# A change to a kernel

A Trainium2 kernel in raw Bass. Each change is traced through the code before it is run; then its result is given, and at the end why.

## The inputs

From the reference program:

~~~python
kernel_name = 'mk_macaron_d2_jaxref_r8_3252b5'
~~~

The reference program's inputs, by name, type and shape:

~~~text
L0_attn_x: float32 [16, 256, 128]
L0_attn_w_qkv: float32 [384, 128]
L0_attn_w_gated: float32 [128, 128]
L0_attn_w_proj: float32 [128, 128]
L0_attn_gn_weight: float32 [128]
L0_attn_gn_bias: float32 [128]
L0_ffn_rW1: float32 [128, 512]
L0_ffn_rb1: float32 [512]
L0_ffn_rW2: float32 [512, 512]
L0_ffn_rb2: float32 [512]
L0_ffn_rW3: float32 [512, 8]
L0_ffn_rb3: float32 [8]
L0_ffn_eW1: float32 [8, 128, 512]
L0_ffn_eb1: float32 [8, 512]
L0_ffn_eW2: float32 [8, 512, 128]
L0_ffn_eb2: float32 [8, 128]
L1_attn_w_qkv: float32 [384, 128]
L1_attn_w_proj: float32 [128, 128]
L1_attn_b_proj: float32 [128]
L1_ffn_wq: float32 [128, 128]
L1_ffn_wk: float32 [128, 128]
L1_ffn_wv: float32 [128, 128]
L1_ffn_wp: float32 [128, 128]
L1_ffn_wo: float32 [128, 128]
L1_ffn_ln1_g: float32 [128]
L1_ffn_ln1_b: float32 [128]
L1_ffn_ln2_g: float32 [128]
L1_ffn_ln2_b: float32 [128]
L1_ffn_sel_w: float32 [128, 32]
L1_ffn_keys: float32 [32, 128, 128]
L1_ffn_values: float32 [32, 128, 128]
~~~

## The kernel

This version passes the check below. Parts that the changes do not touch are left out, as marked.

~~~python
from contextlib import ExitStack
import numpy as np
import concourse.bass as bass
from concourse import mybir
F32 = mybir.dt.float32
F32R = mybir.dt.float32r
BF16 = mybir.dt.bfloat16
U32 = mybir.dt.uint32
ALU = mybir.AluOpType
ACT = mybir.ActivationFunctionType
AX = mybir.AxisListType
P = 128
B, T, C = 16, 256, 128
TT = T // P
H, HD = 16, 8
QUAD = 4
# ... lines 17 to 21 left out
ROWS = 96
# ... lines 23 to 27 left out
        self.psum, self.filled, self.emptied, self.per, self.banks = psum, filled, emptied, per, banks
    def nth(self, item, k):
        return item[0] * self.per + k + 1
    def bank(self, item, k):
        return self.psum[:, (item[1] * self.per + k) % self.banks, :]
# ... lines 33 to 42 left out
    def sb(self, name, shape, dt=F32):
        return self.ctx.enter_context(self.nc.sbuf_tensor(f"{self.tag}_{name}", shape, dt))
# ... lines 45 to 61 left out
def is_first(s, at=0):
    return isinstance(s, int) and s == at
def within(s, first, last):
    return not isinstance(s, int) or first <= s <= last
def before(item, n=1):
# ... lines 67 to 69 left out
def routed_ffn(nc, tag, x_sb, k, w):
    G, GT, NB = B // 2, 4, 2
    S = E0 * CAP
    SW, NW = 2 * CAP, E0 // 2
    W = GT * P
    x_g = x_sb[:, :, :].rearrange("p (g t) c -> p g t c", t=GT)
    with ExitStack() as ctx:
# ... lines 77 to 82 left out
        xt = a.sb("xt", [P, W])
# ... lines 84 to 277 left out
        def _(act):
# ... lines 279 to 288 left out
            def take_x(it):
                act.wait_ge(ra.filled, ra.nth(it, 0))
                nc.scalar.activation(xt_hi[:, :], ra.bank(it, 0), ACT.Copy)
                nc.scalar.activation(xt[:, :], ra.bank(it, 0), ACT.Copy).then_inc(ra.emptied, 1)
# ... lines 293 to 298 left out
            def step(it, inner=False):
# ... lines 300 to 306 left out
                if e:
                    act.wait_ge(ea.filled, ea.nth(e, 0))
                    nc.scalar.activation(xd[:, :, 0, :], ea.bank(e, 0)[:, 0:S].rearrange("p (e s) -> p e s", e=E0),
                                         ACT.Copy).then_inc(ea.emptied, 1)
# ... lines 311 to 330 left out
                if e:
                    act.wait_ge(ea.filled, ea.nth(e, 6))
                    nc.scalar.activation(eos[0:SW, 0, :, :].rearrange("p v c -> p (v c)"), ea.bank(e, 6)[0:SW, :],
                                         ACT.Copy).then_inc(ea.emptied, 1)
                    for t in (0, 2):
                        act.wait_ge(ea.filled, ea.nth(e, 7 + t // 2))
                        nc.scalar.activation(gts[0:SW, t, :, :].rearrange("p v c -> p (v c)"),
                                             ea.bank(e, 7 + t // 2)[0:SW, :], ACT.Copy).then_inc(ea.emptied, 1)
# ... lines 339 to 347 left out
            if w.load is not None:
                for hi, full in ((w.rw1_hi[:, :], w.rw1[:, :]), (w.rw2_hi[:, :, :], w.rw2[:, :, :])):
                    nc.scalar.activation(hi, full, ACT.Copy).then_inc(w.router_hi_ready, 1)
            steps(act, 0, G, step, lead=1, trail=2)
        @block.vector
        def _(dve):
# ... lines 354 to 364 left out
            def ln_apply(it):
                i = it[0]
                dve.wait_ge(ln_rstd, i + 1)
                for t in range(GT):
                    nc.vector.tensor_scalar(xn[:, it[1], t, :], x_g[:, i, t, :], mv[:, t, 0:1], rstd[:, t:t + 1],
                                            ALU.subtract, ALU.mult).then_inc(xn_ready, 1)
# ... lines 371 to 389 left out
            def softmax_divide(it):
# ... lines 391 to 398 left out
                nc.vector.tensor_tensor(sc[:, :, :], ex[:, :, :], den[:, :].unsqueeze(2).to_broadcast([P, GT, E0]),
                                        ALU.mult).then_inc(sc_ready, 1)
# ... lines 401 to 458 left out
            def residual(it):
                dve.wait_ge(ev.filled, ev.nth(it, 9))
                xs = x_g[:, it[0], :, :].rearrange("p t c -> p (t c)")
                nc.vector.scalar_tensor_tensor(xs, ev.bank(it, 9), 0.5, xs, ALU.mult, ALU.add)\
                    .then_inc(ev.emptied, 1)
            def step(it, inner=False):
# ... lines 465 to 467 left out
                if is_first(it[0]):
                    ln_measure(it)
                    ln_apply(it)
                    nc.vector.memset(eos[64:ROWS, :, :, :].rearrange("p b v c -> p (b v c)"), 0.0).then_inc(padded, 1)
                    nc.vector.memset(gts[64:ROWS, :, :, :].rearrange("p t v c -> p (t v c)"), 0.0).then_inc(padded, 1)
                    dve.wait_ge(w.router_loaded, w.router_count)
                    if w.load is not None:
                        for n, (lo, full, hi) in enumerate(((w.rw1_lo[:, :], w.rw1[:, :], w.rw1_hi[:, :]),
# ... lines 476 to 518 left out
                if is_first(it[0]):
# ... lines 520 to 525 left out
        def _(pool):
# ... lines 527 to 531 left out
            def weigh(it):
                pool.wait_ge(d_ready, it[0] + 1)
                nc.gpsimd.tensor_tensor(g[:, it[1], :, :], d[:, it[1], :, :],
                                        sc[:, :, :].rearrange("p t e -> p (t e)").unsqueeze(2)
                                        .to_broadcast([P, GT * E0, CAP]), ALU.mult).then_inc(g_ready, 1)
            def rest_of_x(it):
                pool.wait_ge(ra.emptied, ra.done(it, 0))
                nc.gpsimd.tensor_tensor(xt_lo[:, :], xt[:, :], xt_hi[:, :], ALU.subtract).then_inc(xt_ready, 1)
# ... lines 540 to 544 left out
            def step(it, inner=False):
                s = it[0]
                if is_first(s):
# ... lines 548 to 563 left out
        self.psum, self.filled, self.emptied, self.banks = psum, filled, emptied, banks
# ... lines 565 to 576 left out
    def bank(self, it, name):
        return self.psum[:, self._place(it, name)[1] % self.banks, :]
    def done(self, it, name):
        return self.nth(it, name) + self.banks
class Pipeline:
# ... lines 582 to 589 left out
    def attend(it):
        return before(it, 2) if within(it[0], 2, B + 1) else None
    @staticmethod
    def finish(it):
        return before(it, 3) if within(it[0], 3, B + 2) else None
    @staticmethod
    def run(eng, step):
        steps(eng, 0, Pipeline.LAST, step, lead=3, trail=3)
def heads_of(v):
    def at(vm, par, t):
        whole = vm[:, par, t, :, :]
        return bass.AP(whole.tensor, whole.offset, [list(whole.ap[0]), [C + HD, QUAD], [QUAD * HD, H // QUAD], [1, HD]])
    return at(*v)
STACKED = 16 * 2 * len(RUNS)
def slots_of(part, run, each, n):
    return bass.AP(part.tensor, part.offset, [[each, run], [H * n, HD], [1, H * n]])
def stack_parts(sp, parts, scratch, qs, ks, parts_ready, bounced, stacked, passed, sr):
    def step(it, inner=False):
        i, par = it
        if not is_first(i):
# ... lines 610 to 614 left out
        if not is_first(i) and not is_first(i, 1):
            sp.wait_ge(sr.filled, (i - 1) * H)
            sp.sem_inc(passed, 1)
        sp.wait_ge(bounced, i * 16 + 16)
        for first, run in RUNS:
            for dst, which, part, each in ((qs, 0, QSLOT[first], 0), (ks, 1, 0, 2 * P * T)):
                slots = slots_of(scratch[par, 2 * part + which], run, each, T)
                sp.dma_start(dst[first * HD:(first + run) * HD, par, :, :].rearrange("s h t -> s (h t)"), slots)\
                    .then_inc(stacked, 16)
    steps(sp, 0, B - 1, step, lead=2, trail=2)
    sp.wait_ge(stacked, B * STACKED)
def retention(nc, tag, x_sb, k, io):
    x_b = x_sb[:, :, :].rearrange("p (b t) c -> p b t c", t=TT)
    AB = 4
    LAG = 2
    with ExitStack() as ctx:
        a = Pool_(nc, ctx, tag)
        w0, wp = a.sb("w0", [P, 6, C]), a.sb("wp", [P, C])
        rope, decay, group = a.sb("rope", [P, 4, T]), a.sb("decay", [P, H, T + P]), a.sb("group", [P, P])
        gnw, gnb = a.sb("gnw", [P, 1]), a.sb("gnb", [P, 1])
        stats, mv = a.sb("stats", [P, TT, 6]), a.sb("mv", [P, TT, 2])
        veps, rstd = a.sb("veps", [P, TT]), a.sb("rstd", [P, TT])
        xn = a.sb("xn", [P, TT, C])
        xt = a.sb("xt", [P, T])
        qp, kp = a.sb("qp", [P, 2, T]), a.sb("kp", [P, 2, T])
        qk, rest = a.sb("qk", [P, 2, T]), a.sb("rest", [P, 2, T])
        parts = a.sb("parts", [P, 2, 3, 2, T], BF16)
        qs, ks = k.qs, k.ks
        scratch = nc.dram_tensor(f"{tag}_scratch", (2, 6, P, T), BF16, kind="Internal").ap()
        vm = a.sb("vm", [P, 2, TT, QUAD, C])
# ... lines 645 to 651 stand in the diff
        yn = a.sb("yn", [P, T])
        gated = a.sb("gated", [P, T])
# ... lines 654 to 660 stand in the diff
         y_veps, y_rstd, ga_ready, nb_ready, yn_ready, gated_ready, x_done, passed, decay_loaded) = [a.sem(n) for n in (
             "loaded", "vm_zero", "ln_stats", "ln_aggr", "ln_veps", "ln_rstd", "xn_ready", "qp_turned", "kp_turned",
             "qk_ready", "part1", "rest1", "part2", "parts_ready", "bounced", "stacked", "eg1", "eg2", "one_ready", "silu_ready",
             "av_done", "y_stats", "y_aggr", "dm_ready", "qv_ready", "y_veps", "y_rstd", "ga_ready", "nb_ready",
             "yn_ready", "gated_ready", "x_done", "passed",
# ... lines 666 to 669 left out
        def _(sp):
            for dst, src in ((w0[:, :, :], io["w0"].rearrange("p (n c) -> p n c", c=C)), (rope[:, :, :], io["rope"]),
# ... lines 672 to 674 left out
            sp.dma_start(decay[:, :, :], io["decay"]).then_inc(decay_loaded, 16)
            stack_parts(sp, parts, scratch, qs, ks, parts_ready, bounced, stacked, passed, sr)
        @block.tensor
        def _(pe):
            def fill(it, name):
                pe.wait_ge(desk.emptied, desk.nth(it, name))
                return desk.bank(it, name)
            def attend_scores(it, n):
                h = (n % QUAD) * QUAD + n // QUAD
                pe.wait_ge(sr.emptied, sr.nth(it, n))
                out = sr.bank(it, n)
                nc.tensor.matmul(out[:, 0:T], ks[:, it[1], h, 0:P], qs[:, it[1], h, :], start=True, stop=True)
                nc.tensor.matmul(out[:, T:T + P], ks[:, it[1], h, P:T], qs[:, it[1], h, P:T], start=True,
                                 stop=True).then_inc(sr.filled, 1)
            def attend_values(it, n):
# ... lines 690 to 702 stand in the diff
                if n == 2 and prep:
                    out = fill(it, "v")
                    for t in range(TT):
# ... lines 706 to 742 stand in the diff
                    pe.wait_ge(stacked, b[0] * STACKED + STACKED)
                    if not is_first(b[0]) and not is_first(b[0], 1):
                        pe.wait_ge(yn_ready, b[0] - 1)
                for n in range(H):
# ... lines 747 to 757 stand in the diff
        def _(act):
            act.sem_inc(desk.emptied, 2)
            def taken(it, name):
                act.wait_ge(desk.filled, desk.nth(it, name))
# ... lines 762 to 770 stand in the diff
                        act.wait_ge(vm_zero, 1)
                    for t in range(TT):
                        last = nc.scalar.activation(
# ... lines 774 to 779 stand in the diff
                if prep:
                    bank = taken(it, "g")
                    if not is_first(prep[0]):
                        act.wait_ge(silu_ready, prep[0])
                    nc.scalar.activation(gate[:, :], bank[:, 0:T], ACT.Copy)
                    nc.scalar.activation(eg[:, :], bank[:, 0:T], ACT.Exp, scale=-1.0).then_inc(desk.emptied, 1)
                if end:
                    bank = taken(it, "o")
                    if not is_first(end[0]):
                        act.wait_ge(x_done, end[0])
                    nc.scalar.activation(ob[:, :, :].rearrange("p t c -> p (t c)"), bank[:, 0:T], ACT.Copy)\
                        .then_inc(desk.emptied, 1)
                if new:
                    bank = taken(it, "xt")
                    nc.scalar.activation(xt[:, :], bank[:, 0:T], ACT.Copy).then_inc(desk.emptied, 1)
                    for name, dst in (("q", qp), ("k", kp)):
                        bank = taken(it, name)
                        if not is_first(new[0]):
                            act.wait_ge(qk_ready, new[0] * 2)
                        nc.scalar.activation(dst[:, :, :].rearrange("p u t -> p (u t)"), bank, ACT.Copy)\
                            .then_inc(desk.emptied, 1)
            Pipeline.run(act, step)
        @block.vector
        def _(dve):
            dve.sem_inc(sr.emptied, AB)
            nc.vector.memset(one[:, :], 1.0).then_inc(one_ready, 1)
            def turn(it, new, name):
                src, turned, u = (qp, qp_turned, 0) if name == "q" else (kp, kp_turned, 2)
                dve.wait_ge(desk.emptied, desk.done(it, name))
                nc.vector.tensor_tensor(src[:, :, :], src[:, :, :], rope[:, u:u + 2, :], ALU.mult).then_inc(turned, 1)
            def small(it, n):
# ... lines 811 to 828 stand in the diff
                        nc.vector.scalar_tensor_tensor(nb[:, :], mean[:, :], ga[:, 0:1], gnb[:, :], ALU.mult,
                                                       ALU.subtract).then_inc(nb_ready, 1)
                        dve.wait_ge(nb_ready, b + 1)
                        nc.vector.tensor_scalar(yn[:, :], y_ps[:, par, 0:T], ga[:, 0:1], nb[:, 0:1], ALU.mult,
                                                ALU.subtract).then_inc(yn_ready, 1)
                        dve.wait_ge(yn_ready, b + 1)
                        dve.wait_ge(silu_ready, b + 1)
                        nc.vector.tensor_tensor(gated[:, :], yn[:, :], silu[:, par, :], ALU.mult)\
                            .then_inc(gated_ready, 1)
                if prep:
                    b, par = prep
                    if n == 1:
                        if not is_first(b) and not is_first(b, 1):
                            dve.wait_ge(bounced, b * 16 - 16)
                        dve.wait_ge(qk_ready, b * 2 + 2)
                        nc.vector.tensor_copy(parts[:, par, 0, :, :], qk[:, :, :]).then_inc(part1, 1)
                    if n == 3:
                        dve.wait_ge(rest1, b + 1)
                        nc.vector.tensor_copy(parts[:, par, 1, :, :], rest[:, :, :]).then_inc(part2, 1)
                    if n == 10:
                        dve.wait_ge(eg1, b + 1)
                        nc.vector.reciprocal(eg[:, :], eg[:, :]).then_inc(eg2, 1)
                if new:
                    b = new[0]
                    if n == 5:
                        for t in range(TT):
                            nc.vector.bn_stats(stats[:, t, :], x_b[:, b, t, :]).then_inc(ln_stats, 1)
                        dve.wait_ge(ln_stats, b * TT + TT)
                        nc.vector.memset(k.idle, 0.0)
# ... lines 858 to 864 stand in the diff
                                                    ALU.subtract, ALU.mult).then_inc(xn_ready, 1)
                        if is_first(b):
                            nc.vector.memset(vm[:, :, :, :, :].rearrange("p a b c d -> p (a b c d)"), 0.0)\
                                .then_inc(vm_zero, 1)
                            dve.wait_ge(loaded, LOADS)
                    if n == 14:
                        turn(it, new, "q")
                    if n == 15:
                        turn(it, new, "k")
# ... lines 874 to 889 stand in the diff
                    small(it, n)
            dve.wait_ge(k.loaded, k.loaded_count)
            Pipeline.run(dve, step)
        @block.gpsimd
        def _(pool):
            def step(it, inner=False):
                new, prep, end = Pipeline.start(it), Pipeline.prepare(it), Pipeline.finish(it)
                if prep:
                    b, par = prep
                    pool.wait_ge(part1, b + 1)
                    nc.gpsimd.tensor_tensor(rest[:, :, :], qk[:, :, :], parts[:, par, 0, :, :], ALU.subtract)\
# ... lines 901 to 904 left out
                if end:
                    b = end[0]
                    pool.wait_ge(desk.emptied, desk.done(it, "gv"))
# ... lines 908 to 911 left out
                if new:
                    b = new[0]
# ... lines 914 to 917 left out
                if prep:
                    b, par = prep
# ... lines 920 to 922 left out
                if end:
                    b = end[0]
                    pool.wait_ge(desk.emptied, desk.done(it, "o"))
                    nc.gpsimd.tensor_tensor(x_b[:, b, :, :], x_b[:, b, :, :], ob[:, :, :], ALU.add).then_inc(x_done, 1)
                if prep:
                    b, par = prep
                    pool.wait_ge(eg2, b + 1)
                    if not is_first(b) and not is_first(b, 1):
                        pool.wait_ge(gated_ready, b - 1)
                    nc.gpsimd.tensor_tensor(silu[:, par, :], gate[:, :], eg[:, :], ALU.mult).then_inc(silu_ready, 1)
                if new:
                    b = new[0]
                    for u, (src, turned) in enumerate(((qp, qp_turned), (kp, kp_turned))):
                        pool.wait_ge(turned, b + 1)
                        nc.gpsimd.tensor_tensor(qk[:, u, :], src[:, 0, :], src[:, 1, :], ALU.add).then_inc(qk_ready, 1)
            pool.wait_ge(k.loaded, k.loaded_count)
            pool.wait_ge(one_ready, 1)
            Pipeline.run(pool, step)
def head_at(hs):
    return (hs % QUAD) * QUAD + hs // QUAD
def positions_weights(nc, a, io, w):
    w.selw, w.ln = a.sb("selw", [P, E1]), a.sb("ln", [P, 4])
    w.ws = a.sb("ws", [ROWS, 2, H, C], BF16)
# ... lines 946 to 949 left out
    def load(sp):
# ... lines 951 to 957 left out
        for first, run in RUNS:
            for u in range(2):
                sp.dma_start(w.ws[first * HD:(first + run) * HD, u, :, :].rearrange("s h f -> s (h f)"),
# ... lines 961 to 992 left out
def softmax_attention(nc, tag, x_sb, k, io, w=None, x2t_all=None, gates=None):
    rel = w is not None
    x_b = x_sb[:, :, :].rearrange("p (b t) c -> p b t c", t=TT)
    SB = 2 if rel else 4
    NR, RRS, AHEAD, RAW = 16, 8, 5, 4
    TURN = 2 if rel else 3
    VALUES = TURN + 5
    with ExitStack() as ctx:
# ... lines 1001 to 1004 left out
        xn, xt = a.sb("xn", [P, TT, C]), a.sb("xt", [P, T])
        qk, rest = a.sb("qk", [P, 2, T]), a.sb("rest", [P, 2, T])
        parts = a.sb("parts", [P, 2, 3, 2, T], BF16)
        qs, ks = k.qs, k.ks
        scratch = nc.dram_tensor(f"{tag}_scratch", (2, 6, P, T), BF16, kind="Internal").ap()
        vm = a.sb("vm", [P, 2, TT, QUAD, C])
        nm = a.sb("nm", [P, SB, 2])
        zs = a.sb("zs", [P, 2, TT, H])
        pr = a.sb("pr", [P, 4, 2, T])
        pts = a.sb("pts", [P, 2, TT, QUAD, T])
        rz, rz8, rzb = a.sb("rz", [P, TT, H]), a.sb("rz8", [P, TT, H, HD]), a.sb("rzb", [P, T])
        yn, ob = a.sb("yn", [P, T]), a.sb("ob", [P, TT, C])
        if rel:
# ... lines 1018 to 1027 left out
            x2s = xt
# ... lines 1029 to 1033 left out
        sr = Ring(a.ps("sr", [P, SB, 512]), a.sem("sr_filled"), a.sem("sr_emptied"), NR, SB)
        tr = [Ring(a.ps(f"tr{e}", [P, 1, 512]), a.sem(f"tr{e}_filled"), a.sem(f"tr{e}_emptied"), NR // 2, 1)
              for e in range(2)]
        y_ps = a.ps("y", [P, 512])
        desk = Desk(a.ps("desk", [P, 1, 512]), a.sem("desk_filled"), a.sem("desk_emptied"),
                    [("rz", 3), ("v", 1), ("o", 3)] + ([("x2t", 3), ("sel", 3)] if rel else []) +
                    [("xt", 0), ("qk", 0)], 1)
        if rel:
            ur = Ring(a.ps("ur", [P, 2, 512]), a.sem("ur_filled"), a.sem("ur_emptied"), H, 2)
        names = ("loaded wq_scaled vm_zero ln_stats ln_aggr ln_veps ln_rstd xn_ready part1 rest1 part2 parts_ready "
                 "bounced stacked passed nm_ready av_done rz_ready rz8_ready yn_ready bias_added x_done").split()
        (loaded, wq_scaled, vm_zero, ln_stats, ln_aggr, ln_veps, ln_rstd, xn_ready, part1, rest1, part2, parts_ready,
         bounced, stacked, passed, nm_ready, av_done, rz_ready, rz8_ready, yn_ready, bias_added, x_done) = [
# ... lines 1047 to 1053 left out
        attend, finish, prep, new = Pipeline.attend, Pipeline.finish, Pipeline.prepare, Pipeline.start
        def turning(it, n):
            if n >= TURN:
                return (attend(it), n - TURN)
            return (finish(it), NR - TURN + n)
        def relating(it, n, ahead=AHEAD):
            if n + ahead < NR:
# ... lines 1061 to 1067 stand in the diff
        @block.sync
        def _(sp):
            sp.dma_start(wq[:, :, :], io["w4" if rel else "w5"].rearrange("p (n c) -> p n c", c=C)).then_inc(loaded, 16)
            sp.dma_start(wo[:, :], io["w4p" if rel else "w5p"]).then_inc(loaded, 16)
            if rel:
# ... lines 1073 to 1079 left out
            stack_parts(sp, parts, scratch, qs, ks, parts_ready, bounced, stacked, passed, sr)
        @block.tensor
        def _(pe):
            def fill(it, name):
                pe.wait_ge(desk.emptied, desk.nth(it, name))
                return desk.bank(it, name)
            def relate(b, hs):
# ... lines 1087 to 1091 left out
                for u in range(2):
                    mm = nc.tensor.matmul(out[:, u * T:(u + 1) * T], w.ws[:, u, h, :], qs[:, b[1], h, :],
                                          start=True, stop=True)
                mm.then_inc(ur.filled, 1)
            def scores(b, n):
                r, jj, t = n // QUAD, n // 2 % 2, n % 2
                pe.wait_ge(sr.emptied, sr.nth(b, n))
                if rel and t == 0:
                    pe.wait_ge(rr_lo_ready, b[0] * H + n + 2)
                for x in range(2):
                    h = (2 * jj + x) * QUAD + r
                    out = sr.bank(b, n)[:, x * T:(x + 1) * T]
                    mm = nc.tensor.matmul(out, qs[:, b[1], h, t * P:(t + 1) * P], ks[:, b[1], h, :],
                                          start=True, stop=not rel)
                    if rel:
                        at = (slice(None), (n - t + x) % RRS, slice(t * P, (t + 1) * P))
# ... lines 1108 to 1110 left out
                mm.then_inc(sr.filled, 1)
            def turn_round(b, n):
                ring = tr[n % 2]
                pe.wait_ge(ring.emptied, ring.nth(b, n // 2))
                pe.wait_ge(sr.emptied, sr.done(b, n))
# ... lines 1116 to 1121 left out
            def values(b, r):
# ... lines 1123 to 1126 left out
                for st in range(TT):
                    for j in range(QUAD):
                        q = slice(j * QUAD * HD, (j + 1) * QUAD * HD)
                        mm = nc.tensor.matmul(y_ps[q, 0:T], vm[:, b[1], st, r, q], pts[:, r % 2, st, j, :],
                                              start=(r == 0 and st == 0), stop=(r == QUAD - 1 and st == TT - 1),
                                              skip_group_check=True)
                mm.then_inc(av_done, 1)
            def small(it, n):
                b, e = new(it), finish(it)
                if n == 3 and e:
                    pe.wait_ge(rz8_ready, e[0] + 1)
                    out = fill(it, "rz")
# ... lines 1139 to 1142 left out
                if n == VALUES - 3 and prep(it):
                    out = fill(it, "v")
                    for t in range(TT):
                        mm = nc.tensor.matmul(out[:, t * P:(t + 1) * P], xt[:, t * P:(t + 1) * P], wq[:, 2, :],
                                              start=True, stop=True)
                    mm.then_inc(desk.filled, 1)
                if n == VALUES - 1 and e:
                    out = fill(it, "o")
# ... lines 1151 to 1155 left out
                if rel and n == 10 and e:
                    out = fill(it, "x2t")
# ... lines 1158 to 1161 left out
                if rel and n == 12 and e:
                    out = fill(it, "sel")
# ... lines 1164 to 1167 left out
                if n == 13 and b:
                    pe.wait_ge(xn_ready, b[0] * TT + TT)
                    out = fill(it, "xt")
# ... lines 1171 to 1173 left out
                if n == 15 and b:
                    if is_first(b[0]):
                        pe.wait_ge(loaded, LOADS)
                        pe.wait_ge(wq_scaled, 1)
                    out = fill(it, "qk")
                    for u in range(2):
                        mm = nc.tensor.matmul(out[:, u * T:(u + 1) * T], wq[:, u, :], xt[:, :], start=True, stop=True)
                    mm.then_inc(desk.filled, 1)
            def step(it, inner=False):
                if attend(it) and is_first(attend(it)[0]):
# ... lines 1184 to 1186 left out
                for n in range(NR):
# ... lines 1188 to 1192 left out
                    if attend(it):
                        if n == 0 and not rel:
                            pe.wait_ge(stacked, attend(it)[0] * STACKED + STACKED)
                        scores(attend(it), n)
# ... lines 1197 to 1199 left out
                    for r in range(QUAD):
                        at = VALUES + r * QUAD
                        if n == at and attend(it):
                            values(attend(it), r)
                        if n == at - NR and finish(it):
                            values(finish(it), r)
            pe.wait_ge(k.loaded, k.loaded_count)
            Pipeline.run(pe, step)
        def take_turned(eng, b, n, copy):
# ... lines 1209 to 1211 left out
            if n % QUAD < 2 and (r >= 2 or later_than(b, 1)):
                eng.wait_ge(av_done, b[0] * QUAD + r - 1)
# ... lines 1214 to 1216 left out
        def _(act):
            act.sem_inc(desk.emptied, 1)
            act.sem_inc(tr[1].emptied, 1)
            act.sem_inc(sr.emptied, SB)
            def copy(dst, src_):
                return nc.scalar.activation(dst, src_, ACT.Copy)
            def taken(it, name):
                act.wait_ge(desk.filled, desk.nth(it, name))
                return desk.bank(it, name)
            def exponentials(b, n):
# ... lines 1227 to 1232 left out
                for x in range(2):
                    h = head_at(hs + x)
                    last = nc.scalar.activation(pr[:, n % 4, x, :], sr.bank(b, n)[:, x * T:(x + 1) * T], ACT.Exp,
                                                bias=nm[:, n % SB, x:x + 1], accum_out=zs[:, b[1], t, h:h + 1])
                last.then_inc(sr.emptied, 1)
            def small(it, n):
                b, p, e = new(it), prep(it), finish(it)
# ... lines 1240 to 1242 left out
                if n == VALUES - 3 and p:
# ... lines 1244 to 1246 left out
                    if not is_first(p[0]) and not is_first(p[0], 1):
                        act.wait_ge(av_done, (p[0] - 1) * QUAD)
# ... lines 1249 to 1277 left out
                if n == 15 and b:
# ... lines 1279 to 1281 left out
                    copy(qk[:, :, :].rearrange("p u t -> p (u t)"), bank).then_inc(desk.emptied, 1)
            def round_terms(b, hs):
                act.wait_ge(rr_ready, b[0] * H + hs + 1)
                if hs % 2 == 0 and (hs >= RRS or later_than(b, 1)):
                    act.wait_ge(sr.filled, b[0] * NR + hs + 2 - RRS)
                nc.scalar.activation(rr_hi[:, hs % RRS, :], rr[:, hs % RAW, :], ACT.Copy).then_inc(rr_hi_ready, 1)
# ... lines 1288 to 1303 left out
        def _(dve):
# ... lines 1305 to 1315 left out
            def normalise(dst, value, mv_, rstd_, ready):
                for t in range(TT):
                    nc.vector.tensor_scalar(dst(t), value(t), mv_[:, t, 0:1], rstd_[:, t:t + 1], ALU.subtract,
                                            ALU.mult).then_inc(ready, 1)
            def once():
# ... lines 1321 to 1323 left out
                nc.vector.memset(vm[:, :, :, :, :].rearrange("p a b c d -> p (a b c d)"), 0.0).then_inc(vm_zero, 1)
# ... lines 1325 to 1328 left out
            def maxima(b, n):
                dve.wait_ge(sr.filled, sr.nth(b, n))
                nc.vector.tensor_reduce(nm[:, n % SB, :], sr.bank(b, n).rearrange("p (x s) -> p x s", x=2), AX.X,
                                        ALU.max, negate=True).then_inc(nm_ready, 1)
            def rotate(b, hs):
                dve.wait_ge(ur.filled, ur.nth(b, hs))
                if hs >= 2 or later_than(b, 1):
                    dve.wait_ge(rr_ready, b[0] * H + hs - 1)
                nc.vector.tensor_tensor(tmp[:, hs % 2, :, :], ur.bank(b, hs).rearrange("p (u t) -> p u t", u=2),
                                        turn[:, :, :], ALU.mult).then_inc(ur.emptied, 1)
# ... lines 1339 to 1376 left out
            def small(it, n):
                b, p, e = new(it), prep(it), finish(it)
                if e:
                    i, par = e
                    if n == 1:
                        dve.wait_ge(sr.emptied, sr.done(e, NR - 1))
# ... lines 1383 to 1386 left out
                    if n == VALUES - 3:
                        dve.wait_ge(av_done, (i + 1) * QUAD)
                        dve.wait_ge(desk.emptied, desk.done(it, "rz"))
                        nc.vector.tensor_tensor(yn[:, :], y_ps[:, 0:T], rzb[:, :], ALU.mult).then_inc(yn_ready, 1)
# ... lines 1391 to 1403 left out
                if p:
                    i, par = p
                    if n == 1:
                        if not is_first(i) and not is_first(i, 1):
                            dve.wait_ge(bounced, i * 16 - 16)
                        dve.wait_ge(desk.emptied, desk.done(before(it), "qk"))
                        nc.vector.tensor_copy(parts[:, par, 0, :, :], qk[:, :, :]).then_inc(part1, 1)
# ... lines 1411 to 1445 left out
        def _(pool):
# ... lines 1447 to 1451 left out
            def add_forms(b, hs):
                if hs >= RAW or later_than(b, 1):
                    pool.wait_ge(rr_lo_ready, b[0] * H + hs + 1 - RAW)
# ... lines 1455 to 1457 left out
            def rest_of_terms(b, hs):
                pool.wait_ge(rr_hi_ready, b[0] * H + hs + 1)
                nc.gpsimd.tensor_tensor(rr_lo[:, hs % RRS, :], rr[:, hs % RAW, :], rr_hi[:, hs % RRS, :], ALU.subtract)\
                    .then_inc(rr_lo_ready, 1)
            def small(it, n):
                b, p, e = new(it), prep(it), finish(it)
                if p:
                    i, par = p
                    if n == 1:
                        pool.wait_ge(part1, i + 1)
                        nc.gpsimd.tensor_tensor(rest[:, :, :], qk[:, :, :], parts[:, par, 0, :, :], ALU.subtract)\
# ... lines 1469 to 1501 left out
            Pipeline.run(pool, step)
def mixture(nc, tag, x_sb, k, w, x2t, gates):
    G, GT = 8, 4
    HB, OB = 4, 4
    LAG = 2
    CHUNK = 8
    with ExitStack() as ctx:
# ... lines 1509 to 1523 left out
        def _(pe):
            def hidden(it, e):
                g, par = it
                if is_first(g) and e % CHUNK == 0:
# ... lines 1528 to 1543 left out
            def step(it, inner=False):
                for e in range(E1 + LAG):
                    if e < E1:
                        hidden(it, e)
                    if e >= LAG:
                        output(it, e - LAG)
            steps(pe, 0, G - 1, step)
        @block.scalar
        def _(act):
            act.sem_inc(hr.emptied, HB)
            def split_x(it):
                nc.scalar.activation(x_hi[:, it[1], :], x2_g[:, it[0], :], ACT.Copy).then_inc(x_hi_ready, 1)
# ... lines 1556 to 1563 left out
            for c in range(0, E1, CHUNK):
                nc.scalar.activation(keys_hi[:, c:c + CHUNK, :], w.keys[:, c:c + CHUNK, :], ACT.Copy)\
# ... lines 1566 to 1568 left out
        def _(dve):
            dve.sem_inc(our.emptied, OB)
            def step(it, inner=False):
# ... lines 1572 to 1574 left out
                for e in range(E1):
                    dve.wait_ge(our.filled, our.nth(it, e))
                    for t in range(GT):
                        out = our.bank(it, e)[:, t * P:(t + 1) * P]
                        if e == 0:
                            last = nc.vector.tensor_scalar(acc[:, t, :], out, gg[:, t, e:e + 1], None, ALU.mult)
                        else:
                            if t == 0:
                                dve.wait_ge(our.emptied, our.done(it, e - 1))
                            last = nc.vector.scalar_tensor_tensor(acc[:, t, :], out, gg[:, t, e:e + 1], acc[:, t, :],
                                                                  ALU.mult, ALU.add)
                    last.then_inc(our.emptied, 1)
                dve.wait_ge(our.emptied, our.done(it, E1 - 1))
                nc.vector.scalar_tensor_tensor(x_g[:, g, :, :], acc[:, :, :], 0.5, x_g[:, g, :, :], ALU.mult, ALU.add)
            dve.wait_ge(w.experts_loaded, w.experts_count)
            for n, c in enumerate(range(0, E1, CHUNK)):
# ... lines 1591 to 1604 left out
def constants(nc, a, cst):
# ... lines 1606 to 1618 left out
    k.qs, k.ks = a.sb("qs", [ROWS, 2, H, T], BF16), a.sb("ks", [ROWS, 2, H, T], BF16)
    return k
def load_x(nc, k, x, x_sb, ws):
    with ExitStack() as ctx:
        a = Pool_(nc, ctx, "load")
        x_in, table_in, zeroed = a.sem("x_in"), a.sem("table_in"), a.sem("zeroed")
# ... lines 1625 to 1630 left out
        @block.vector
        def _(dve):
            nc.vector.memset(k.ones_bf, 1.0).then_inc(k.loaded, 1)
            nc.vector.memset(k.eps, EPS).then_inc(k.loaded, 1)
            nc.vector.memset(k.minus_half, -0.5).then_inc(k.loaded, 1)
# ... lines 1636 to 1651 stand in the diff
        stored = a.sem("stored")
        block = ctx.enter_context(nc.Block())
        @block.sync
        def _(sp):
            sp.dma_start(out.rearrange("b (t p) c -> p (b t) c", p=P), x_sb[:, :, :]).then_inc(stored, 16)
# ... lines 1657 to 1684 left out
def program(nc, io, stages=(1, 2, 3, 4, 5, 6)):
    with ExitStack() as ctx:
# ... lines 1687 to 1691 left out
        load_x(nc, k, io["x"], x_sb, w.ws)
# ... lines 1693 to 1711 left out
def shape_tables():
# ... lines 1713 to 1721 left out
    rope = np.repeat(rope.transpose(2, 0, 1), H, 0)
    gamma = 1.0 - 2.0 ** (-5.0 - np.arange(H))
    diff = np.arange(T)[None, :] - np.arange(P)[:, None]
    decay = np.where(diff[:, None, :] >= 0, gamma[None, :, None] ** np.maximum(diff, 0)[:, None, :], 0.0)
    decay = np.concatenate([decay, decay[:, :, 0:P]], 2) * HD ** -0.5
    group = np.kron(np.eye(H), np.full((HD, HD), 1.0 / HD))
# ... lines 1728 to 1732 left out
    return {"cst": f(cst), "rope": f(rope), "decay": f(decay), "group": f(group), "pe": f(pe), "turn": f(turn)}
def layouts(v):
    v = {n: np.asarray(a) for n, a in v.items()}
    swap = np.arange(C) ^ 1
    dh = np.arange(C).reshape(H, HD).T.reshape(-1)
# ... lines 1738 to 1740 left out
    out = {
# ... lines 1742 to 1748 left out
        "w0": np.concatenate([qkv0[0][dh].T, qkv0[0][swap][dh].T, qkv0[1][dh].T, qkv0[1][swap][dh].T, v["L0_attn_w_gated"].T,
# ... lines 1750 to 1771 left out
~~~

## The check

Each version is built for the chip and then run in the instruction-level simulator with its race detector on. The run must end, and the outputs must be finite and agree with the reference within bounds. A version can fail by a data race, a semaphore race, a deadlock, NaN or inf, wrong values, a read of memory that it has not written, or a refusal by the build. The simulator fills memory that was never written with NaN and refuses most reads of bytes that still belong to an earlier tile.

## Change 1, to the kernel above

~~~diff
--- before.py
+++ after.py
@@ -645,7 +645,7 @@
         one = a.sb("one", [P, 1])
         gate, eg = a.sb("gate", [P, T]), a.sb("eg", [P, T])
         silu = a.sb("silu", [P, 2, T])
-        att = a.sb("att", [P, AB, T + P])
+        att = a.sb("att", [P, 8, T + P])
         ystats, ymv = a.sb("ystats", [P, 6]), a.sb("ymv", [P, 2])
         mean, dmean, qv, var = [a.sb(n, [P, 1]) for n in ("mean", "dmean", "qv", "var")]
         veps_y, rstd_y, ga, nb = [a.sb(n, [P, 1]) for n in ("veps_y", "rstd_y", "ga", "nb")]
@@ -654,7 +654,7 @@
         ob = a.sb("ob", [P, TT, C])
         y_ps = a.ps("y", [P, 2, 512])
         desk = Desk(a.ps("desk", [P, 2, 512]), a.sem("desk_filled"), a.sem("desk_emptied"),
-                    [("gm", 3), ("v", 1), ("gv", 3), ("g", 1), ("o", 3), ("xt", 0), ("q", 0), ("k", 0)], 2)
+                    [("v", 1), ("gm", 3), ("gv", 3), ("g", 1), ("xt", 0), ("o", 3), ("q", 0), ("k", 0)], 2)
         sr = Ring(a.ps("sr", [P, AB, 512]), a.sem("sr_filled"), a.sem("sr_emptied"), H, AB)
         (loaded, vm_zero, ln_stats, ln_aggr, ln_veps, ln_rstd, xn_ready, qp_turned, kp_turned, qk_ready, part1, rest1,
          part2, parts_ready, bounced, stacked, eg1, eg2, one_ready, silu_ready, av_done, y_stats, y_aggr, dm_ready, qv_ready,
@@ -690,13 +690,13 @@
                 r, j = n // QUAD, n % QUAD
                 q = slice(j * QUAD * HD, (j + 1) * QUAD * HD)
                 pe.wait_ge(sr.emptied, sr.done(it, n))
-                nc.tensor.matmul(y_ps[q, it[1], 0:T], vm[:, it[1], 0, r, q], att[:, n % AB, 0:T],
+                nc.tensor.matmul(y_ps[q, it[1], 0:T], vm[:, it[1], 0, r, q], att[:, n % 8, 0:T],
                                  start=(r == 0), stop=False, skip_group_check=True)
-                nc.tensor.matmul(y_ps[q, it[1], P:T], vm[:, it[1], 1, r, q], att[:, n % AB, T:T + P],
+                nc.tensor.matmul(y_ps[q, it[1], P:T], vm[:, it[1], 1, r, q], att[:, n % 8, T:T + P],
                                  start=False, stop=(r == QUAD - 1), skip_group_check=True).then_inc(av_done, 1)
             def small(it, n):
                 new, prep, end = Pipeline.start(it), Pipeline.prepare(it), Pipeline.finish(it)
-                if n == 1 and end:
+                if n == 3 and end:
                     pe.wait_ge(y_aggr, end[0] + 1)
                     nc.tensor.matmul(fill(it, "gm")[:, 0:1], group[:, :], ymv[:, 0:1], start=True, stop=True)\
                         .then_inc(desk.filled, 1)
@@ -706,37 +706,37 @@
                         mm = nc.tensor.matmul(out[:, t * P:(t + 1) * P], xt[:, t * P:(t + 1) * P], w0[:, 5, :],
                                               start=True, stop=True)
                     mm.then_inc(desk.filled, 1)
-                if n == 4 and end:
+                if n == 6 and end:
                     pe.wait_ge(qv_ready, end[0] + 1)
                     nc.tensor.matmul(fill(it, "gv")[:, 0:1], group[:, :], qv[:, :], start=True, stop=True)\
                         .then_inc(desk.filled, 1)
-                if n == 6 and prep:
+                if n == 7 and prep:
                     nc.tensor.matmul(fill(it, "g")[:, 0:T], w0[:, 4, :], xt[:, :], start=True, stop=True)\
                         .then_inc(desk.filled, 1)
-                if n == 9 and end:
+                if n == 12 and end:
                     out = fill(it, "o")
                     pe.wait_ge(gated_ready, end[0] + 1)
                     for t in range(TT):
                         mm = nc.tensor.matmul(out[:, t * P:(t + 1) * P], gated[:, t * P:(t + 1) * P], wp[:, :],
                                               start=True, stop=True)
                     mm.then_inc(desk.filled, 1)
-                if n == 11 and new:
+                if n == 10 and new:
                     pe.wait_ge(xn_ready, new[0] * TT + TT)
                     out = fill(it, "xt")
                     for t in range(TT):
                         mm = nc.tensor.transpose(out[:, t * P:(t + 1) * P], xn[:, t, :], k.ident)
                     mm.then_inc(desk.filled, 1)
-                if n in (13, 14) and new:
+                if n in (14, 15) and new:
                     if is_first(new[0]):
                         pe.wait_ge(loaded, LOADS)
                     pe.wait_ge(desk.emptied, desk.done(it, "xt"))
-                    out = fill(it, "qk"[n - 13])
+                    out = fill(it, "qk"[n - 14])
                     for u in range(2):
-                        mm = nc.tensor.matmul(out[:, u * T:(u + 1) * T], w0[:, 2 * (n - 13) + u, :], xt[:, :],
+                        mm = nc.tensor.matmul(out[:, u * T:(u + 1) * T], w0[:, 2 * (n - 14) + u, :], xt[:, :],
                                               start=True, stop=True)
                     mm.then_inc(desk.filled, 1)
             def step(it, inner=False):
-                b = Pipeline.attend(it)
+                b, end = Pipeline.attend(it), Pipeline.finish(it)
                 if b:
                     if is_first(b[0]):
                         pe.wait_ge(vm_zero, 1)
@@ -747,11 +747,10 @@
                     small(it, n)
                     if b:
                         attend_scores(b, n)
-                        if n >= LAG:
-                            attend_values(b, n - LAG)
-                if b:
-                    for n in range(H - LAG, H):
-                        attend_values(b, n)
+                    if n >= LAG and b:
+                        attend_values(b, n - LAG)
+                    if n < LAG and end:
+                        attend_values(end, H + n - LAG)
             pe.wait_ge(k.loaded, k.loaded_count)
             Pipeline.run(pe, step)
         @block.scalar
@@ -762,9 +761,6 @@
                 return desk.bank(it, name)
             def step(it, inner=False):
                 new, prep, end = Pipeline.start(it), Pipeline.prepare(it), Pipeline.finish(it)
-                if end:
-                    bank = taken(it, "gm")
-                    nc.scalar.activation(mean[:, :], bank[:, 0:1], ACT.Copy).then_inc(desk.emptied, 1)
                 if prep:
                     bank = taken(it, "v")
                     if is_first(prep[0]):
@@ -774,6 +770,9 @@
                             heads_of((vm, prep[1], t)),
                             bank[:, t * P:(t + 1) * P].rearrange("p (j r d) -> p r j d", r=QUAD, d=HD), ACT.Copy)
                     last.then_inc(desk.emptied, 1)
+                if end:
+                    bank = taken(it, "gm")
+                    nc.scalar.activation(mean[:, :], bank[:, 0:1], ACT.Copy).then_inc(desk.emptied, 1)
                 if end:
                     bank = taken(it, "gv")
                     nc.scalar.activation(var[:, :], bank[:, 0:1], ACT.Copy).then_inc(desk.emptied, 1)
@@ -811,18 +810,19 @@
                 new, prep, end = Pipeline.start(it), Pipeline.prepare(it), Pipeline.finish(it)
                 if end:
                     b, par = end
-                    if n == 0:
+                    if n == 2:
+                        dve.wait_ge(av_done, b * H + H)
                         nc.vector.bn_stats(ystats[:, :], y_ps[:, par, 0:T]).then_inc(y_stats, 1)
                         dve.wait_ge(y_stats, b + 1)
                         nc.vector.memset(k.idle, 0.0)
                         nc.vector.bn_aggr(ymv[:, :], ystats[:, :]).then_inc(y_aggr, 1)
-                    if n == 2:
+                    if n == 4:
                         dve.wait_ge(desk.emptied, desk.done(it, "gm"))
                         nc.vector.tensor_tensor(dmean[:, :], ymv[:, 0:1], mean[:, :], ALU.subtract).then_inc(dm_ready, 1)
                         dve.wait_ge(dm_ready, b + 1)
                         nc.vector.scalar_tensor_tensor(qv[:, :], dmean[:, :], dmean[:, 0:1], ymv[:, 1:2], ALU.mult,
                                                        ALU.add).then_inc(qv_ready, 1)
-                    if n == 7:
+                    if n == 9:
                         dve.wait_ge(y_rstd, b + 1)
                         nc.vector.tensor_tensor(ga[:, :], rstd_y[:, :], gnw[:, :], ALU.mult).then_inc(ga_ready, 1)
                         dve.wait_ge(ga_ready, b + 1)
@@ -858,7 +858,7 @@
                         for t in range(TT):
                             last = nc.vector.bn_aggr(mv[:, t, :], stats[:, t, :])
                         last.then_inc(ln_aggr, 1)
-                    if n == 8:
+                    if n == 7:
                         dve.wait_ge(ln_rstd, b + 1)
                         for t in range(TT):
                             nc.vector.tensor_scalar(xn[:, t, :], x_b[:, b, t, :], mv[:, t, 0:1], rstd[:, t:t + 1],
@@ -874,16 +874,14 @@
             def decayed(b, n):
                 h = (n % QUAD) * QUAD + n // QUAD
                 dve.wait_ge(sr.filled, sr.nth(b, n))
-                if not (is_first(b[0]) and n < AB):
-                    dve.wait_ge(av_done, b[0] * H + n - AB + 1)
-                nc.vector.tensor_tensor(att[:, n % AB, :], sr.bank(b, n)[:, 0:T + P], decay[:, h, :], ALU.mult)\
+                if not (is_first(b[0]) and n < 8):
+                    dve.wait_ge(av_done, b[0] * H + n - 8 + 1)
+                nc.vector.tensor_tensor(att[:, n % 8, :], sr.bank(b, n)[:, 0:T + P], decay[:, h, :], ALU.mult)\
                     .then_inc(sr.emptied, 1)
             def step(it, inner=False):
                 b, end = Pipeline.attend(it), Pipeline.finish(it)
                 if b and is_first(b[0]):
                     dve.wait_ge(decay_loaded, 16)
-                if end:
-                    dve.wait_ge(av_done, end[0] * H + H)
                 for n in range(H):
                     if b:
                         decayed(b, n)
@@ -1061,7 +1059,7 @@
                 return (attend(it), n + ahead)
             return (prep(it), n + ahead - NR)
         def acts(n):
-            return rel or n % 2 == 1
+            return rel or (n % 2 == 1 and n % 4 != 3)
         def later_than(b, first):
             return not isinstance(b[0], int) or b[0] >= first
         LOADS = 16 * (4 if rel else 3)
@@ -1636,16 +1634,13 @@
             dve.wait_ge(table_in, 16)
             nc.vector.tensor_copy(k.tri_bf, k.table[:, P:2 * P]).then_inc(k.loaded, 1)
             dve.sem_inc(k.loaded, 1)
-            for rows in (slice(32, 64), slice(64, ROWS)):
-                nc.vector.memset(k.qs[rows, :, :, :].rearrange("p a h t -> p (a h t)"), 0.0)
+            for tile, rows in ((k.qs, slice(32, 64)), (k.qs, slice(64, ROWS)), (k.ks, slice(32, 64))):
+                nc.vector.memset(tile[rows, :, :, :].rearrange("p a h t -> p (a h t)"), 0.0)
         @block.gpsimd
         def _(pool):
-            for n, tile in enumerate((ws, k.ks)):
-                for m, rows in enumerate((slice(32, 64), slice(64, ROWS))):
-                    if n or m:
-                        pool.wait_ge(zeroed, 2 * n + m)
-                    nc.gpsimd.memset(tile[rows, :, :, :].rearrange("p a h t -> p (a h t)"), 0.0).then_inc(zeroed, 1)
-            pool.wait_ge(zeroed, 4)
+            for n, (tile, rows) in enumerate(((ws, slice(32, 64)), (ws, slice(64, ROWS)), (k.ks, slice(64, ROWS)))):
+                nc.gpsimd.memset(tile[rows, :, :, :].rearrange("p a h t -> p (a h t)"), 0.0).then_inc(zeroed, 1)
+                pool.wait_ge(zeroed, n + 1)
 def store_x(nc, x_sb, out):
     with ExitStack() as ctx:
         a = Pool_(nc, ctx, "store")
~~~

### Trace

1. Hunks in order.
 - `att` grows from `AB`=4 to 8 slots.
 - The retention `desk` order becomes v, gm, gv, g, xt, o, q, k, over 2 banks.
 - `attend_values` indexes `att` by `n % 8`.
 - PE `small`: gm at 3, gv at 6, g at 7, o at 12, xt at 10, q/k at 14/15.
 - PE `step`: the last two `attend_values` of an item move into the next step (n = 0, 1, on `end`).
 - ACT: the gm take moves behind v.
 - DVE: y statistics at n=2 with an `av_done` wait, gm use at 4, `ga` at 9, `xn` at 7; `decayed` uses 8 slots; the step-level `av_done` wait goes.
 - Softmax `acts` leaves n%4==3 to the other engine.
 - `load_x`: the `k.ks` rows 32:64 memset moves from Pool to DVE; the `zeroed` waits are rearranged.

2. The `att` ring. `decayed(b, n)` waits `av_done >= b*16 + n - 7` and writes slot n%8. At b=0, n=8 that is 1, so values(0) has finished with slot 0. At b=1, n=0 it is 9, so values 0 to 8 of item 0 are done, and slot 0 was last read by value 8. At b=1, n=6 it is 15, covering value 14, which used slot 6. 16 is a multiple of 8, so slots line up across items. Reader: `sr.emptied >= sr.done(it, n)` orders the read after the DVE write. The ring holds.
 Growth is 4·384·4 = 6144 bytes per partition; the total cannot be formed from the printed lines.

3. Can the deferred values deadlock? In a steady step PE at n=0 runs scores(b,0), then values(end,14), which needs `sr.emptied` for the previous item's 14. DVE produced that in its previous step. At n=1 values(end,15) likewise. DVE at n=2 waits `av_done >= b*H + H` for `end`; PE reaches this before any wait on DVE's n=2 work, since scores 2 and 3 need only earlier emptyings. PE then waits `y_aggr` at n=3, which DVE gives at n=2. DVE `decayed` at n=8 needs value 0 of the same item, issued at PE n=2. No cycle here.

4. Does ACT overwrite `vm` under a deferred value? `prep` is one item back and `end` three back, so they share parity. ACT writes `vm[:, par]` after `taken(it, "v")`. PE fills v at n=2, after values 14 and 15 at n=0 and 1. The Trainium skill's TensorE page says matmuls start and complete in program order, so the `desk.filled` increment on the v matmul follows those reads. That closes it. `y_ps` for `end` and for `b` have opposite parity, hence different banks; the wait `yn_ready >= b-1` guards the reuse before item b.

5. Now the desk order against its users. PE order in a step with all of new, prep, end: v(2), gm(3), gv(6), g(7), xt(10), o(12), q(14), k(15). This agrees with the list. ACT order, as printed: v, gm, gv, g, then
 `if end: bank = taken(it, "o")`, then `if new: bank = taken(it, "xt")`, then q, k.
 The diff does not reorder those. The desk has xt before o, ACT empties o before xt. Does anything count on the order of emptying?

6. Numbers within one full step, relative to its start. ACT opens with `act.sem_inc(desk.emptied, 2)`, so before v the count is 2 and each use adds 1. Indices: v0, gm1, gv2, g3, xt4, o5, q6, k7. A fill of index i waits i+1, and `done` is `nth + banks`, so i+3.
 - xt fill waits 5 (v, gm, gv emptied); o fill waits 6 (g emptied too).
 - After g the count is 6. ACT waits `desk.filled` for o, value 6, which also implies xt filled. It copies o into `ob` and increments: count 7.
 - Only then does it copy xt into `xt[:, :]`: count 8.
 No hang: o needs `gated_ready`, which depends on gv, `y_rstd` and the earlier item's `silu`, none on xt being emptied.

7. PE at n=14 executes `pe.wait_ge(desk.emptied, desk.done(it, "xt"))`, i.e. 7, and `fill(it, "q")`, also 7. Both are met by the increment of the o copy. The xt copy, the next ACT instruction, may still be running. PE then:
 - reads `xt[:, :]` as moving operand while ACT writes it;
 - writes desk bank 6%2=0 with q, where xt (index 4, bank 0) is still being read by ACT.
 The former is an SBUF race, the latter a PSUM write against read in one bank, which the Trainium skill's PSUM page names as a collision.

8. Does another wait of PE order it behind ACT's xt copy? Between n=12 and n=14 PE waits `sr.emptied` for scores and values, from DVE. DVE up to n=14 waits, among others, `sr.filled`, `av_done`, `desk.done(it, "gm")` (4), `bounced`, `qk_ready`, `rest1`, `ln_rstd`, `eg1`, `y_rstd`, `silu_ready`, none printed as tied to this step's xt copy; DVE's `turn(it, new, "q")` at n=14 comes after q. Pool waits `desk.done(it, "o")` = 8, which does include the xt copy, but gives `x_done`, on which only ACT is seen to wait. Nothing printed closes the gap.
 It starts with the first step having both `end` and `new`, step 3, and recurs through the steady steps. In steps 0 to 2 there is no o, so xt's emptying is counted correctly.

9. Remaining places. `acts`: in the non-rel attention tr[1] is now emptied by ACT for n%4==1 and apparently DVE for n%4==3. Each ring has one bank, so PE refills only after the preceding emptying, and increments alternate through `filled`; the body of `take_turned` is partly left out. `load_x`: rows (32:64) and (64:96) each span 32 partitions, regions are disjoint between DVE and Pool, and Pool's waits run 1, 2, 3 after each memset.
 The `xn` write at n=7 precedes PE's n=10 transpose through `xn_ready`.

10. Weighing: the ring, the deferred values and the memsets hold. The desk order mismatch leaves the q matmul unordered with the xt copy, on SBUF and on PSUM, in every step from 3 while new items remain. The wait counts still balance, so no hang comes first. The forecast is that the race detector reports a data race in retention.

Verdict before the run: it fails with a data race (chance of passing: 4 in 100).

### Result

The version failed with a data race.

~~~text
RaceCondition: Single-core race (core 0)
READ(r2_xt) without proper synchronization with prior op WRITE(r2_xt) which is Activation instruction #291, but this READ is only synchronized with Activation instructions through #290.
Prior Instruction I-3398 : ACT Activation wait:S[r2_desk_filled]>=18 out=[dt.float32@r2_xt_set:[[256, 128], [1, 256]]] in=[dt.float32@r2_desk_set+512:[[1024, 128], [1, 256]], 0, 1, 0] func=ActivationFunctionType.Copy  update:S[r2_desk_emptied]++1
Current Instruction I-2683 :  PE Matmult wait:S[r2_desk_emptied]>=20 out=[dt.float32@r2_desk_set+512:[[1024, 128], [1, 256]]] in=[dt.float32@r2_xt_set:[[256, 128], [1, 256]], dt.float32@r2_w0_set:[[768, 128], [1, 128]]] start_tensor_calc=True stop_tensor_calc=True tile_size=(128, 128) tile_position=(0, 0) 
~~~

## Trying a fix

Step 7 found this fault. The `r2_desk_emptied` >= 20 wait of PE I-2683 is met by the `o` copy, while ACT I-3398, instruction #291, still writes `r2_xt` from the same desk bank. ACT must take `xt` before `o`, keeping the desk list and PE order of the change.

~~~diff
--- before.py
+++ after.py
@@ -783,4 +783,7 @@
                     nc.scalar.activation(gate[:, :], bank[:, 0:T], ACT.Copy)
                     nc.scalar.activation(eg[:, :], bank[:, 0:T], ACT.Exp, scale=-1.0).then_inc(desk.emptied, 1)
+                if new:
+                    bank = taken(it, "xt")
+                    nc.scalar.activation(xt[:, :], bank[:, 0:T], ACT.Copy).then_inc(desk.emptied, 1)
                 if end:
                     bank = taken(it, "o")
@@ -790,6 +793,4 @@
                         .then_inc(desk.emptied, 1)
                 if new:
-                    bank = taken(it, "xt")
-                    nc.scalar.activation(xt[:, :], bank[:, 0:T], ACT.Copy).then_inc(desk.emptied, 1)
                     for name, dst in (("q", qp), ("k", kp)):
                         bank = taken(it, name)
~~~

ACT now empties v, gm, gv, g, xt, o, q, k, the order of the desk list. Within a full step the xt copy makes the count 7, which the q matmul waits for, and the o copy makes it 8, which k and Pool wait for. The xt fill at n=10 needs nothing from o, so no cycle arises. The remaining risk is a hidden fault in the softmax `acts` split, whose helper lines are partly left out. Chance of passing: 85 in 100.

The patched version passed the check.

The race in retention is gone. The patch cures the fault: in step 3 the xt copy now makes the count 20 and the o copy 21. All of the change stays; only the ACT order of two copies swaps, so the o copy now waits for the xt copy. The softmax `acts` split and the `load_x` memsets passed with the rest, untested alone. The patched version was not run on a chip.

## Why change 1 failed

The rule, from the code: `done` is only a count taken from the `desk` list, so a `done` wait covers its use only if ACT's emptying of that use is among the increments that reach the count. Keeping the list in the order in which ACT empties the banks ensures this. The kernel before the change listed o before xt, and PE filled and ACT emptied them in that order, so `done` for xt covered its copy.

A chip is exposed too. No printed wait holds the q matmul back until the xt copy has finished, and both instructions use desk bank 1 (`+512`), a pairing for which the PSUM page of the Trainium skill gives a collision error and wrong data.

The trace in hindsight. Steps 5 to 7 decided it, and the message confirms both the xt write/read pair and the first step affected, step 3. One false detail, in step 7: "desk bank 6%2=0 with q" and "xt (index 4, bank 0)". Earlier steps use 3 + 5 + 5 = 13 desk slots, so the step starts at index 13, q is 19 and xt 17, both bank 1; the shared bank stands. Step 9 on `acts` rested on left-out lines of `take_turned`. The first run stopped before settling it; the patched version keeps the new `acts` and passed.

To carry over. When a change reorders a list of uses behind one counting semaphore, compare it with the order in which the consumer empties them as well as the order in which the producer fills them, and recount each `done` value.
